# A change to a kernel

A Trainium2 kernel in raw Bass. Each change is traced through the code before it is run; then its result is given, and at the end why.

## The inputs

The reference program's inputs, by name, type and shape:

~~~text
x: float32 [128, 32, 256]
ctx_1024: float32 [128, 257, 256]
L0_xattn_Wq: float32 [256, 256]
L0_xattn_bq: float32 [256]
L0_xattn_Wk: float32 [256, 256]
L0_xattn_bk: float32 [256]
L0_xattn_Wv: float32 [256, 256]
L0_xattn_bv: float32 [256]
L0_xattn_Wo: float32 [256, 256]
L0_xattn_bo: float32 [256]
L0_attn_w_Q: float32 [256, 256]
L0_attn_w_K: float32 [256, 256]
L0_attn_w_V: float32 [256, 256]
L0_ffn_router_w: float32 [8, 256]
L0_ffn_w_gate: float32 [8, 512, 256]
L0_ffn_w_up: float32 [8, 512, 256]
L0_ffn_w_down: float32 [8, 256, 512]
L1_xattn_Wq: float32 [256, 256]
L1_xattn_Wo: float32 [256, 256]
L1_attn_W_qkv: float32 [256, 3072]
L1_attn_W_out: float32 [1024, 256]
L1_ffn_weight: float32 [256, 256]
~~~

## The kernel

This version passes the check below. Parts that the changes do not touch are left out, as marked.

~~~python
from contextlib import ExitStack
import numpy as np
import concourse.bass as bass
from concourse import mybir
F32 = mybir.dt.float32
F32R = mybir.dt.float32r
BF16 = mybir.dt.bfloat16
U32 = mybir.dt.uint32
I32 = mybir.dt.int32
ALU = mybir.AluOpType
ACT = mybir.ActivationFunctionType
AX_X = mybir.AxisListType.X
P = 128
B, T, D = 128, 32, 256
S = 257
S_EVEN = S + 1
KD = D // P
H = 16
BPG = P // T
G = B * T // P
GPS = 4
SB = -(-S // 32)
SP = SB * 32
SG = G // GPS
BPS = BPG * GPS
HPH = H // KD
XD = D // H
HG = 4
E, HID = 8, 512
# ... lines 30 to 32 left out
N_SPLIT = E * 2 * KD
N_TILES = 2 * B * T // P + E - 1
E_FIRST, E_SECOND = 3, 5
CHUNK, ROUTE_STEPS = 16, 13
READY = B - 25
D1 = 64
F1 = H * D1
QK, W_TILES = 2 * F1 // P, 3
LN_EPS = 1e-5
NEG_INF = -1e9
TABLES = {"ident": P, "pair_scale": 2, "causal": T, "cos": T, "sin": T, "ones": P, "below": P,
          "minus_half": GPS, "count": P, "from_end": 1}
# ... lines 45 to 50 stand in the diff
        self.sem, self.name, self.by = stack.enter_context(nc.semaphore(name)), name, by
        self.events = list(events)
        self.value = {e: by * (n + 1) for n, e in enumerate(self.events)}
        self.raised = 0
    def at(self, *event):
        assert self.events[self.raised] == event, (self.name, self.events[self.raised], event)
        self.raised += 1
        return self.sem, self.by
class Engine:
    def __init__(self, do):
        self.do, self.seen = do, {}
    def wait_ge(self, count, *event):
        value = count.value[event]
        if self.seen.get(count.name, 0) < value:
            self.do.wait_ge(count.sem, value)
            self.seen[count.name] = value
class Ring:
    def __init__(self, tiles):
        self.tiles, self.n, self.emptied, self.holds = tiles, 0, [None] * len(tiles), {}
    def take(self, what, count, *event):
        slot = self.n % len(self.tiles)
        self.n += 1
        before, self.emptied[slot] = self.emptied[slot], (count, *event)
        self.holds[what] = self.tiles[slot]
        return self.tiles[slot], before
    def __getitem__(self, what):
        return self.holds[what]
# ... lines 78 to 84 left out
class Signals:
    def __init__(self, nc, stack):
        def count(name, events, by=1):
            return Count(nc, stack, name, events, by)
# ... lines 89 to 95 left out
        self.w_in = {}
        for tag, names in (("x0", "kvqo"), ("s0", "qkv"), ("moe", ("router",)), ("x1", "qo"),
                           ("s1", ("qkv0", "qkv1", "qkv2", "out"))):
# ... lines 99 to 105 stand in the diff
        self.norms = {"x0": norms, "s0": norms, "x1": norms, "s1": norms, "moe": NormSignals(count, "ln_moe", ("moe",))}
        self.xT_hi, self.xT_lo = (count("xT_" + n, grid(("x0", "x1", "s1"), s, k)) for n in ("hi", "lo"))
# ... lines 108 to 111 left out
        self.k_ps, self.k = count("k_ps", between((b, k), (s, k))), count("k", between((b, k), (s, k)))
        self.v_ps = count("v_ps", grid(b, k) + grid(("s0",), s, k))
        self.v = count("v", between((b, k), (s, k)))
        self.score, self.neg_max, self.exp = count("score", cross(b)), count("neg_max", cross(b, range(2))), count("exp", cross(b, h))
# ... lines 116 to 151 left out
        self.r_qkv_ps = count("r_qkv_ps", [event for n in range(1 - GPS, G) for event in [
            *[("qk", m) for m in range((n + GPS - 1) * GPS, (n + GPS) * GPS) if m in blocks], *[("v", n, c) for c in half if n >= 0]]])
# ... lines 154 to 166 left out
def grid(*ranges):
    out = [()]
    for r in ranges:
        out = [(*head, x) for head in out for x in r]
    return out
# ... lines 172 to 175 left out
def split_product(pe, out, lhs, rhs, pieces):
    steps = []
    for k in range(pieces):
        (lh, ll), (rh, rl) = lhs(k), rhs(k)
        steps += [(lh, rh), (lh, rl), (ll, rh)]
    for n, (a, b) in enumerate(steps):
        last = pe.do.matmul(out, a, b, start=n == 0, stop=n == len(steps) - 1)
    return last
class Split:
    def __init__(self, nc, stack, name, shape, tiles=None):
        self.hi, self.lo = tiles or [stack.enter_context(nc.sbuf_tensor(f"{name}_{part}", shape, F32R)) for part in ("hi", "lo")]
    def pair(self, at):
        return at(self.hi), at(self.lo)
class Weight(Split):
    def __init__(self, nc, stack, s, tag, name, dram, stages, tiles=None):
# ... lines 191 to 196 stand in the diff
        for i, stage in enumerate(self.stages):
            sp.do.dma_start(stage[:, 0:self.columns], self.dram[:, i * self.columns:(i + 1) * self.columns]).then_inc(
                *self.s.w_in[self.tag, self.name].at(i))
    def split_hi(self, act, *some):
        for i, stage in enumerate(self.stages):
            if some and i not in some:
                continue
# ... lines 204 to 222 stand in the diff
    def __init__(self, nc, stack, s, tag, X, consts, dest, buffers=1, on_act=False, tiles=None, held=1):
        self.s, self.tag, self.X, self.consts, self.dest, self.held = s, tag, X, consts, dest, held
        self.c, self.on_act = s.norms[tag], on_act
        t = tiles or (lambda n, shape: stack.enter_context(nc.sbuf_tensor(f"ln_{n}_{tag}", shape, F32)))
# ... lines 227 to 237 left out
    def take_stats(self, dve, i, j):
        c, tag, own = self.c, self.tag, self.own(i)
        dve.do.bn_stats(self.stats[:, j, :], self.X[:, GPS * i + j, :]).then_inc(*c.stats.at(tag, i, j))
        dve.wait_ge(c.stats, tag, i, j)
        dve.do.bn_aggr(self.mv[:, own.start + j, :], self.stats[:, j, :]).then_inc(*c.aggr.at(tag, i, j))
        if j == GPS - 1:
            dve.wait_ge(c.aggr, tag, i, j)
            if self.on_act and i >= self.held:
                dve.wait_ge(c.xn if self.held > 1 else c.shift, tag, i - self.held)
            dve.do.tensor_scalar(self.var[:, own], self.mv[:, own, 1], LN_EPS, None, ALU.add).then_inc(*c.var.at(tag, i))
            if self.on_act:
                dve.do.tensor_scalar(self.minus_mean[:, own], self.mv[:, own, 0], -1.0, None, ALU.mult).then_inc(*c.mean.at(tag, i))
    def root(self, pool, i):
        c, tag, own = self.c, self.tag, self.own(i)
        pool.wait_ge(c.var, tag, i)
        if self.on_act and i >= self.held:
            pool.wait_ge(c.xn, tag, i - self.held)
        pool.do.tensor_tensor(self.rstd[:, own], self.var[:, own], self.consts["minus_half"][:, :], ALU.pow).then_inc(*c.rstd.at(tag, i))
        if self.on_act:
            pool.wait_ge(c.rstd, tag, i)
            pool.wait_ge(c.mean, tag, i)
            pool.do.tensor_tensor(self.shift[:, own], self.minus_mean[:, own], self.rstd[:, own], ALU.mult).then_inc(*c.shift.at(tag, i))
    def scale(self, dve, i):
        c, tag, first = self.c, self.tag, self.own(i).start
        dve.wait_ge(c.rstd, tag, i)
        if i >= len(self.xn):
            dve.wait_ge(c.T, tag, i - len(self.xn), KD - 1)
        for j in range(GPS):
            n = first + j
            ins = dve.do.tensor_scalar(self.rows(i)[:, j, :], self.X[:, GPS * i + j, :], self.mv[:, n, 0:1],
                                       self.rstd[:, n:n + 1], ALU.subtract, ALU.mult)
        ins.then_inc(*c.xn.at(tag, i))
    def scale_on_act(self, act, i, some=range(GPS)):
        c, tag, first = self.c, self.tag, self.own(i).start
        act.wait_ge(c.shift, tag, i)
        if i >= len(self.xn):
            act.wait_ge(c.T, tag, i - len(self.xn), KD - 1)
        for j in some:
            n = first + j
            ins = act.do.activation(self.rows(i)[:, j, :], self.X[:, GPS * i + j, :], ACT.Identity, bias=self.shift[:, n:n + 1],
                                    scale=self.rstd[:, n:n + 1])
        if some[-1] == GPS - 1:
            ins.then_inc(*c.xn.at(tag, i))
# ... lines 281 to 288 left out
        bank, emptied = ring.take(("xT", i, k), self.s.xT_lo, self.tag, i, k)
        self.turn_to(pe, i, k, bank, emptied)
    def at(self, t, i, k):
        return t[:, k, :] if t.shape[2] == GPS * P else t[:, k, i * GPS * P:(i + 1) * GPS * P]
# ... lines 293 to 300 left out
        dve.do.tensor_tensor(self.at(dest.lo, i, k), ring["xT", i, k][:, :], self.at(dest.hi, i, k).bitcast(F32),
                             ALU.subtract).then_inc(*self.s.xT_lo.at(self.tag, i, k))
    def await_turned(self, pe, i):
        pe.wait_ge(self.s.xT_hi, self.tag, i, KD - 1)
        pe.wait_ge(self.s.xT_lo, self.tag, i, KD - 1)
class Gates:
# ... lines 307 to 311 left out
    def allocate(self, nc, stack):
        self.whole = stack.enter_context(nc.sbuf_tensor("gate_whole", [P, HID], F32))
        self.hi = stack.enter_context(nc.sbuf_tensor("gate_hi", [P, HID], F32R))
# ... lines 315 to 317 left out
    def load(self, sp, p):
        e, k = divmod(p, 2 * KD)
        if p:
            sp.wait_ge(self.s.gate_left, p - 1, "lo")
        sp.do.dma_start(self.whole[:, :], self.experts[e][:, k * HID:(k + 1) * HID]).then_inc(*self.s.gate_in.at(p))
# ... lines 323 to 327 left out
    def split_lo(self, pool, p):
        pool.wait_ge(self.s.w_hi, "gate", p)
        pool.do.tensor_tensor(self.whole[:, :].bitcast(F32R), self.whole[:, :], self.hi[:, :].bitcast(F32), ALU.subtract).then_inc(
            *self.s.gate_lo.at(p))
    def leave(self, sp, p):
        e, k = divmod(p, 2 * KD)
        at = (KD * e + k % KD) * HID
# ... lines 335 to 346 left out
class Ready:
    END = 229344
    def __init__(self, nc, s, X, consts, mats):
# ... lines 350 to 355 left out
        def part(at, size, k):
            return tile[:, at:at + size].rearrange("p (k c) -> p k c", k=k)
# ... lines 358 to 361 left out
        self.ln = LayerNorm(nc, None, s, "s0", X, consts, None, 0, on_act=True, tiles=small, held=SG - 1)
        self.ln.xn.append(part(0, GPS * D, GPS))
        self.w = {"q": part(GPS * D, w, KD), "k": part(GPS * D + w, w, KD), "v": part(ctx, w, KD)}
        self.xT = part(ctx + w, KD * GPS * P, KD)
    def load(self, sp, names):
        for n in names:
            sp.do.dma_start(self.w[n], self.mats[n]).then_inc(*self.s.w_in["s0", n].at(0))
    def turn(self, pe, k, banks):
        bank, emptied = banks.take(("ready", k), self.s.t_xT, 0, k)
        self.ln.turn_to(pe, 0, k, bank, emptied)
    def keep_turned(self, act, k, banks):
        act.wait_ge(self.ln.c.T, "s0", 0, k)
        act.do.activation(self.xT[:, k, :], banks["ready", k][:, :], ACT.Copy).then_inc(*self.s.t_xT.at(0, k))
class Opening:
    EARLY = 3
    def __init__(self, nc):
# ... lines 378 to 381 left out
        self.w_in = nc.alloc_sbuf_tensor_at("w_in_first", [P, KD * D], F32, offset=self.offset + (2 * ctx + y + 6 * wide) * 4)
# ... lines 383 to 387 left out
        pieces = [split[:, i * wide:(i + 1) * wide].rearrange("p (k s) -> p k s", k=KD) for i in range(6)]
        self.ctxT = [Split(nc, None, None, None, pieces[2 * i:2 * i + 2]) for i in range(3)]
        self.stages = [loaded[:, i:i + F1] for i in (2 * ctx, 2 * ctx + F1, 0, F1, 2 * F1, 3 * F1)]
    def allocate(self, nc, stack, s, X, consts, mats):
        assert nc.sbuf_base == self.offset
        stack.enter_context(nc.sbuf_tensor("opening", [P, self.size], F32))
        split = self.split
        self.xT = Split(nc, stack, "xT_first", [P, KD, GPS * P])
# ... lines 396 to 401 stand in the diff
        sp.do.dma_start(self.w_in[:, :], w.rearrange("p a b -> p (a b)")).then_inc(*s.w_in["x1", "q"].at(0))
        for b in range(self.EARLY):
            sp.do.dma_start(self.ctx_in[0][:, b, :, :], ctx[0][:, b, :, :]).then_inc(*s.ctx_in[b % BPG].at("x1", b))
        for n in range(3):
            sp.wait_ge(s.y_left[n], max(t for t in range(N_TILES) if t % 3 == n))
        for n in range(2):
            sp.do.dma_start(self.y_in[:, n, :, :], y_out.rearrange("(n i g p) d -> n i p g d", n=2, i=SG, p=P)[n, 0]).then_inc(
                *s.y_in.at(0, n))
class CrossAttention:
    def __init__(self, nc, stack, s, tag, X, ctx, consts, mats, biases, first, share=None, y_out=None, x_left=None, gates=None, opening=None, ready=None):
# ... lines 412 to 415 left out
        def sb(name, shape, dt=F32):
            return stack.enter_context(nc.sbuf_tensor(f"{name}_{tag}", shape, dt))
        def split(name, shape):
            return Split(nc, stack, f"{name}_{tag}", shape)
        self.opening, self.ready = opening, ready
        self.xT = opening.xT if opening else split("xT", [P, KD, GPS * P])
        self.ln = LayerNorm(nc, stack, s, tag, X, consts, self.xT, on_act=bool(opening))
# ... lines 423 to 438 left out
        self.w = {n: Weight(nc, stack, s, tag, n, mats[n], [opening.w_in if opening else sb(f"w_in_{n}", [P, KD * D])])
# ... lines 440 to 443 left out
        self.bq = sb("bq", [P, KD, 2]) if biases else None
        self.v_out = [nc.dram_tensor(f"v_out{i}_{tag}", (P, HG * SB * (XD + 1)), F32, kind="Internal").ap()
                      for i in range(4)] if self.v_is_k else None
        self.y_in = opening.y_in if opening else None
        self.ps = stack.enter_context(nc.psum_tensor(f"ps_score_{tag}", [P, HG, 512], F32))
        self.banks = Ring([stack.enter_context(nc.psum_tensor(f"ps_{i}_{tag}", [P, 512], F32)) for i in range(3)])
        self.ps_v = stack.enter_context(nc.psum_tensor(f"ps_v_{tag}", [P, 2, HG, XD + 1], F32))
        assert not ready or nc.sbuf_base <= ready.limit
    def sync(self, sp):
# ... lines 453 to 484 left out
        def load_y(i, some=("x", 0, 1)):
# ... lines 486 to 516 left out
        for i in range(B + 1):
# ... lines 518 to 531 left out
            if self.gates:
                piece = self.gates.step(i, 0)
                if piece is not None:
                    self.gates.load(sp, piece)
                piece = self.gates.step(i, 2)
                if piece is not None:
                    self.gates.leave(sp, piece)
            if self.ready and i in (B - 6, B - 2):
                sp.wait_ge(s.ctx_hi, tag, i + 1)
                sp.wait_ge(s.ctx_lo, tag, i + 1)
                self.ready.load(sp, "qk" if i == B - 6 else "v")
# ... lines 543 to 550 stand in the diff
            bank, emptied = banks.take(("q", n, m), s.q, tag, n, m, 1)
            self.ln.await_turned(pe, n)
            if emptied:
                pe.wait_ge(*emptied)
            w["q"].await_split(pe)
            split_product(pe, bank[:, :], lambda k: w["q"].part(k, m * P, (m + 1) * P),
                          lambda k: self.xT.pair(lambda t: t[:, k, :]), KD).then_inc(*s.q_ps.at(tag, n, m))
        def project_k(b, m):
# ... lines 559 to 562 left out
            w["k"].await_split(pe)
            if emptied:
                pe.wait_ge(*emptied)
            split_product(pe, bank[:, 0:S_EVEN], lambda k: w["k"].part(k, m * P, (m + 1) * P),
                          lambda k: self.ctxT[b % 3].pair(lambda t: t[:, k, 0:S_EVEN]), KD).then_inc(*s.k_ps.at(tag, b, m))
        def project_v(b, j):
# ... lines 569 to 572 left out
            w["v"].await_split(pe)
            if emptied:
                pe.wait_ge(*emptied)
            split_product(pe, bank[:, 0:S_EVEN], lambda k: w["v"].part(k, j * P, (j + 1) * P),
                          lambda k: self.ctxT[b % 3].pair(lambda t: t[:, k, 0:S_EVEN]), KD).then_inc(*s.v_ps.at(b, j))
# ... lines 578 to 605 left out
        def project_out(a):
            out = [banks.take(("o", 2 * a + c), s.x_out, tag, 2 * a + c) for c in range(2)]
            pe.wait_ge(s.attn, tag, 4 * a + 3)
            pe.wait_ge(s.w_in[tag, "o"], 0)
# ... lines 610 to 629 left out
        for i in range(B + self.lag + 4):
# ... lines 631 to 633 left out
            if 0 <= i - self.lag < B:
                weigh_v(i - self.lag)
# ... lines 636 to 641 stand in the diff
                        project_v(i + 2, half)
                for m in range(KD):
                    project_k(i + 2, m)
# ... lines 645 to 650 stand in the diff
                self.ln.turn(pe, n, j - 8, banks)
            if self.opening and n == SG and j in (8, 9):
# ... lines 653 to 657 left out
    def scalar(self, act):
        s, tag, banks = self.s, self.tag, self.banks
        def q(n, m):
# ... lines 661 to 665 left out
            for x in range(2):
                act.do.activation(self.q[n % 2][:, m, :, x, :], banks["q", n, m][:, :].rearrange("p (s q) -> p s q", q=T),
                                  ACT.Identity, bias=self.bq[:, m, x:x + 1] if self.biases else 0.0,
                                  scale=self.consts["pair_scale"][:, x:x + 1]).then_inc(*s.q.at(tag, n, m, x))
        def ctx_hi(b):
            g, j = b // BPG, b % BPG
            act.wait_ge(s.ctx_in[b % BPG], tag, b)
            if b >= 3:
                act.wait_ge(s.k_ps, tag, b - 3, KD - 1)
            act.do.activation(self.ctxT[b % 3].hi[:, :, 0:S], self.ctx_in[g % 2][:, j, :, :], ACT.Copy).then_inc(
# ... lines 676 to 714 left out
        for piece in range(KD):
# ... lines 716 to 719 left out
        for i in range(B + self.lag + 4):
# ... lines 721 to 728 left out
            if self.gates:
                piece = self.gates.step(i, 1)
                if piece is not None:
                    self.gates.split_hi(act, piece)
            if i + 2 < B:
# ... lines 734 to 739 stand in the diff
            if self.opening and n == SG and j in (8, 9):
                act.wait_ge(s.q_ps, tag, SG - 1, KD - 1)
                self.opening.ln.keep_hi(act, 0, j - 8, banks)
# ... lines 743 to 748 stand in the diff
            if n < SG and j in (12, 13):
                q(n, j - 12)
    def vector(self, dve):
        s, tag, banks = self.s, self.tag, self.banks
        def find_max(b, half):
            dve.wait_ge(s.score, tag, b)
            if b >= 2:
                dve.wait_ge(s.exp, tag, b - 2, HG - 1)
            r = slice(2 * half, 2 * half + 2)
            dve.do.tensor_reduce(self.neg_max[b % 2][:, r], self.ps[:, r, 0:S], AX_X, ALU.max, negate=True).then_inc(
# ... lines 759 to 774 left out
        def turn_prob(b):
            dve.wait_ge(s.exp, tag, b, HG - 1)
# ... lines 777 to 846 left out
        for piece in range(KD):
            self.ln.keep_lo(dve, 0, piece, banks)
        for i in range(B + self.lag + 4):
# ... lines 850 to 873 left out
            if self.opening and (i == 4 or j == 12 and n + 1 < SG):
                ahead = 1 if i == 4 else n + 1
                dve.wait_ge(s.y_added, ahead)
                for group in range(GPS):
                    self.ln.take_stats(dve, ahead, group)
# ... lines 879 to 881 left out
            if self.opening and n == SG:
# ... lines 883 to 896 stand in the diff
                self.ready.ln.scale(dve, 0)
            if self.ready and 0 <= i - READY < (SG - 1) * GPS:
                group, of = divmod(i - READY, GPS)
                dve.wait_ge(s.x_bias, tag, i - READY)
                self.ready.ln.take_stats(dve, group, of)
# ... lines 902 to 907 left out
    def gpsimd(self, pool):
        s, tag = self.s, self.tag
        def ctx_lo(b):
            g, j = b // BPG, b % BPG
            pool.wait_ge(s.ctx_in[b % BPG], tag, b)
            if b >= 3:
                pool.wait_ge(s.k_ps, tag, b - 3, KD - 1)
            pool.wait_ge(s.ctx_hi, tag, b)
            pool.do.tensor_tensor(self.ctxT[b % 3].lo[:, :, 0:S], self.ctx_in[g % 2][:, j, :, :],
                                  self.ctxT[b % 3].hi[:, :, 0:S].bitcast(F32), ALU.subtract).then_inc(*s.ctx_lo.at(tag, b))
# ... lines 918 to 942 left out
        for i in range(B + self.lag + 4):
# ... lines 944 to 946 left out
            if self.gates:
                piece = self.gates.step(i, 1)
                if piece is not None:
                    self.gates.split_lo(pool, piece)
            if not self.opening and n < SG and j == 5:
# ... lines 952 to 959 stand in the diff
                add_y(1, j)
# ... lines 961 to 972 left out
class SelfSoftmax:
    def __init__(self, s, order, tiles, score, scale, bound):
        self.s, self.order, self.t, self.score, self.scale, self.bound = s, order, tiles, score, scale, bound
# ... lines 976 to 979 left out
    def scores(self, pe, g, q_k):
# ... lines 981 to 987 left out
        ins.then_inc(*s.s_score.at("s1", g))
# ... lines 989 to 1047 left out
        at, self.free = self.free, self.free + -(-int(np.prod(shape[1:])) * 4 // 32) * 32
# ... lines 1049 to 1055 left out
        self.ln, self.w = ready.ln, ready.w
        self.ln.xn.append(sb("ln_xn1", [P, GPS, D]))
        self.xT = [ready.xT, sb("xT1", [P, KD, GPS * P])]
# ... lines 1059 to 1066 left out
        self.ps = stack.enter_context(nc.psum_tensor("ps_score_s0", [P, HG, 512], F32))
# ... lines 1068 to 1082 left out
        bank, emptied = banks.take(("xT", i, k), self.s.t_xT, i, k)
# ... lines 1084 to 1089 left out
    def project(self, pe, i, name, m, banks):
        bank, emptied = banks.take((name, i, m), self.s.t_kept[name], "s0", i, m)
        pe.wait_ge(self.s.t_xT, i, KD - 1)
        pe.wait_ge(self.s.w_in["s0", name], 0)
        if emptied:
            pe.wait_ge(*emptied)
        for k in range(KD):
            ins = pe.do.matmul(bank[:, :], self.w[name][:, k, m * P:(m + 1) * P], self.xT[i % 2][:, k, :], start=k == 0, stop=k == KD - 1)
        ins.then_inc(*self.s.t_ps[name].at("s0", i, m))
# ... lines 1099 to 1189 left out
        self.ln = LayerNorm(nc, stack, s, "moe", X, consts, None, 2, on_act=True)
        self.xT = [sb(f"xT{i}", [P, KD, GPS * P]) for i in range(2)]
# ... lines 1192 to 1194 left out
    def load(self, sp):
        sp.wait_ge(self.s.v_zero, "s0")
        sp.do.dma_start(self.router[:, :, 0:E], self.mats["router"]).then_inc(*self.s.w_in["moe", "router"].at(0))
# ... lines 1198 to 1204 left out
    def scale(self, act, i):
        if i >= 2:
            act.wait_ge(self.s.xn_left[i % 2], i - 2, "xn")
        self.ln.scale_on_act(act, i)
    def turn(self, pe, i, k, banks):
        bank, emptied = banks.take(("rows", i, k), self.s.m_xT, i, k)
# ... lines 1211 to 1218 left out
        bank, emptied = banks.take(("logit", i), s.route, i, 0)
# ... lines 1220 to 1289 left out
    def count(self, pe, i, banks):
        bank, emptied = banks.take(("count", i), self.s.plan, "placed", i)
        pe.wait_ge(self.s.route, i, ROUTE_STEPS - 1)
        if emptied:
            pe.wait_ge(*emptied)
        out = bank[:, 0:(GPS + 1) * E]
        for d in range(GPS + 1):
            ins = pe.do.matmul(out, (self.ones if d else self.below)[:, :],
                               self.both[:, i, GPS - d:2 * GPS + 1 - d, :].rearrange("p g e -> p (g e)"), start=d == 0, stop=d == GPS)
        ins.then_inc(*self.s.counted.at(i))
# ... lines 1300 to 1316 left out
        self.banks = Ring([stack.enter_context(nc.psum_tensor(f"ps_{i}_s0", [P, 512], F32)) for i in range(2)])
# ... lines 1318 to 1330 left out
        for g, now, j, after, rows, routed in self.steps():
# ... lines 1332 to 1348 left out
        a, router, banks = self.self, self.router, self.banks
# ... lines 1350 to 1352 left out
        for g, now, j, after, rows, routed in self.steps():
# ... lines 1354 to 1377 left out
        a, router, banks = self.self, self.router, self.banks
# ... lines 1379 to 1383 left out
        for g, now, j, after, rows, routed in self.steps():
# ... lines 1385 to 1404 left out
        a, router, banks = self.self, self.router, self.banks
# ... lines 1406 to 1412 left out
        for g, now, j, after, rows, routed in self.steps():
# ... lines 1414 to 1448 left out
        for g, now, j, after, rows, routed in self.steps():
# ... lines 1450 to 1455 left out
class Experts:
    def __init__(self, nc, stack, s, X, consts, gates, routed, places, w, xn_out, y_out, load_next):
# ... lines 1458 to 1464 left out
        self.w, self.gate_hi = w.tile, stack.enter_context(nc.sbuf_tensor("w_hi_moe", [P, E * W_GATE], F32R))
# ... lines 1466 to 1470 left out
        self.pair, self.over = sb("pair", [P, N_TILES]), sb("over", [P, N_TILES])
        self.to_pair, self.from_token = sb("to_pair", [P, N_TILES], U32), sb("from_token", [P, N_TILES], U32)
        self.x_in = [sb(f"x_in{i}", [P, D]) for i in range(4)]
        with ExitStack() as planning:
            def scratch(name, shape, dt=F32):
                return planning.enter_context(nc.sbuf_tensor(f"{name}_moe", shape, dt))
# ... lines 1477 to 1487 left out
        self.banks = Ring([ps(str(i)) for i in range(4)])
# ... lines 1489 to 1492 left out
        s, banks = self.s, self.banks
# ... lines 1494 to 1571 left out
        s, banks = self.s, self.banks
# ... lines 1573 to 1600 left out
        s, banks = self.s, self.banks
# ... lines 1602 to 1609 left out
            dve.do.tensor_scalar(self.ends[1][:, E:], total, 1.0 / P, (P / 2 - 0.5) / P, ALU.mult, ALU.add).then_inc(*s.plan.at("tiles"))
            dve.wait_ge(s.plan, "tiles")
# ... lines 1612 to 1637 left out
            tiles = self.consts["count"][0:1, 0:N_TILES].unsqueeze(2).to_broadcast([1, N_TILES, E])
# ... lines 1639 to 1665 left out
            dve.do.tensor_tensor(self.pair[:, :], self.over[:, :], code[:, 0:N_TILES], ALU.subtract).then_inc(*s.plan.at("pair"))
# ... lines 1667 to 1674 left out
        dve.do.tensor_copy(self.numbers[:, :], self.consts["count"][:, :]).then_inc(*s.plan.at("zero"))
# ... lines 1676 to 1730 left out
class BitLinear:
    def __init__(self, nc, stack, s, X, consts, weight, banks, out):
        self.s, self.X, self.consts, self.weight, self.banks, self.out = s, X, consts, weight, banks, out
# ... lines 1734 to 1737 left out
        self.wscale, self.inv_scale = sb("scale", [P, 1]), sb("inv_scale", [P, 1])
        self.wq = sb("wq", [P, KD * D], BF16)
# ... lines 1740 to 1744 left out
    def load(self, sp):
        sp.do.dma_start(self.w32[:, :], self.weight.rearrange("p a b -> p (a b)")).then_inc(*self.s.bit_w_in.at())
# ... lines 1747 to 1750 left out
        bank, emptied = self.banks.take("bit_w", self.s.bit_w, 1)
# ... lines 1752 to 1771 left out
    def take_stats(self, dve, g):
        s = self.s
        dve.wait_ge(s.s_x1, g)
        dve.do.bn_stats(self.stats[:, g, :], self.X[:, g, :]).then_inc(*s.bit_stats.at(g))
        dve.wait_ge(s.bit_stats, g)
        dve.do.bn_aggr(self.mv[:, g, :], self.stats[:, g, :]).then_inc(*s.bit_aggr.at(g))
        if g % GPS == GPS - 1:
            sg = slice(g - GPS + 1, g + 1)
            dve.wait_ge(s.bit_aggr, g)
            dve.do.tensor_scalar(self.minus_mean[:, sg], self.mv[:, sg, 0], -1.0, None, ALU.mult)
            dve.do.tensor_scalar(self.var[:, sg], self.mv[:, sg, 1], LN_EPS, None, ALU.add).then_inc(*s.bit_var.at(g // GPS))
    def root(self, pool, i):
        sg = slice(i * GPS, (i + 1) * GPS)
        pool.wait_ge(self.s.bit_var, i)
        pool.do.tensor_tensor(self.rstd[:, sg], self.var[:, sg], self.consts["minus_half"][:, :], ALU.pow).then_inc(
            *self.s.bit_rstd.at(i, "rstd"))
        pool.wait_ge(self.s.bit_rstd, i, "rstd")
        pool.do.tensor_tensor(self.shift[:, sg], self.minus_mean[:, sg], self.rstd[:, sg], ALU.mult).then_inc(
            *self.s.bit_rstd.at(i, "shift"))
    def scale_on_act(self, act, i):
        s, xn = self.s, self.xn[i % 2]
        act.wait_ge(s.bit_rstd, i, "shift")
        if i >= 2:
            act.wait_ge(s.bit_T, (i - 1) * GPS - 1)
        for j in range(GPS):
            g = i * GPS + j
            ins = act.do.activation(xn[:, j, :], self.X[:, g, :], ACT.Identity, bias=self.shift[:, g:g + 1],
                                    scale=self.rstd[:, g:g + 1])
        ins.then_inc(*s.bit_xn.at(i))
# ... lines 1801 to 1822 left out
        bank, emptied = self.banks.take(("z", g), self.s.bit_zT, g)
# ... lines 1824 to 1836 left out
        bank, emptied = self.banks.take(("bit_y", g), self.s.bit_x, g)
# ... lines 1838 to 1848 left out
        dve.do.scalar_tensor_tensor(out=self.X[:, g, :], in0=self.banks["bit_y", g][:, 0:D], scalar=self.back[:, g:g + 1],
                                    in1=self.X[:, g, :], op0=ALU.mult, op1=ALU.add).then_inc(*self.s.bit_x.at(g))
class SelfAttention1:
    def __init__(self, nc, stack, s, X, consts, mats, out, opening):
        self.s, self.X, self.consts = s, X, consts
        tag = self.tag = "s1"
        def sb(name, shape, dt=F32):
            return stack.enter_context(nc.sbuf_tensor(f"{name}_{tag}", shape, dt))
        self.xT = [opening.xT, Split(nc, stack, f"xT1_{tag}", [P, KD, GPS * P])]
        self.ln = opening.ln
# ... lines 1859 to 1861 left out
        self.v = opening.stages[0:2]
        self.t = softmax_tiles(sb, [opening.stages[i][:, c:c + H * T] for i in (4, 5) for c in (0, H * T)])
        attnT = nc.alloc_sbuf_tensor_at("attnT_s1", [P, 2 * F1], F32R, offset=opening.offset)
# ... lines 1865 to 1872 stand in the diff
        self.bit = BitLinear(nc, stack, s, X, consts, mats["bit"], self.banks, out)
        flat = lambda a: a[:, :, :].rearrange("p a b -> p (a b)")
        self.wqkv = [opening.wq, *opening.wkv]
        for i in (1, 2):
            self.wqkv[i].hi, self.wqkv[i].lo = [stack.enter_context(nc.sbuf_tensor(f"w_qkv{i}_s1_{part}", [P, KD * F1], F32R))
                                                for part in ("hi", "lo")]
        self.wout = Weight(nc, stack, s, tag, "out", mats["out"], [flat(a) for a in self.bit.xn])
# ... lines 1880 to 1883 left out
    def cell(self, m):
        n, part, a = m // QK, m % QK // GPS, m % GPS
        return self.cells[:, a * GPS:(a + 1) * GPS, part, :] if n % 2 else self.cells[:, a * GPS + part, :, :]
    def cell_of(self, g, m):
        n, of, part, a = g // GPS, g % GPS, m // GPS, m % GPS
# ... lines 1889 to 1891 left out
    def steps(self):
        for g in range(1 - GPS, G + 2 + 2 * GPS):
            n, part = divmod(g + GPS - 1, GPS)
            done, jd = divmod(g - GPS - 2, GPS)
# ... lines 1896 to 1901 stand in the diff
            for m in self.blocks(g):
# ... lines 1903 to 1908 left out
            if 0 <= last < G and last % GPS == GPS - 1:
                self.bit.store(sp, last // GPS)
        sp.wait_ge(s.stored, SG - 1)
    def tensor(self, pe):
        s, tag, banks = self.s, self.tag, self.banks
# ... lines 1914 to 1919 stand in the diff
            self.wqkv[i].await_split(pe)
            split_product(pe, bank[:, :], lambda k: self.wqkv[i].part(k, c * P, (c + 1) * P),
                          lambda k: self.xT[n % 2].pair(lambda a: a[:, k, :]), KD).then_inc(*s.r_qkv_ps.at("qk", m))
        def project_v(g, c):
            n, j = g // GPS, g % GPS
            bank, emptied = banks.take(("v", g, c), s.s_v, tag, g, c)
            self.ln.await_turned(pe, n)
            if emptied:
                pe.wait_ge(*emptied)
            self.wqkv[2].await_split(pe)
            split_product(pe, bank[:, :], lambda k: self.xT[n % 2].pair(lambda a: a[:, k, j * P:(j + 1) * P]),
                          lambda k: self.wqkv[2].part(k, c * 512, (c + 1) * 512), KD).then_inc(*s.r_qkv_ps.at("v", g, c))
# ... lines 1932 to 1934 left out
        def project_out(g):
# ... lines 1936 to 1940 left out
            self.wout.await_split(pe)
            split_product(pe, bank[:, 0:D], lambda k: self.attnT.pair(lambda a: a[:, k * P:(k + 1) * P]),
                          lambda k: self.wout.part(k, 0, D), F1 // P).then_inc(*s.a_o_ps.at(g))
        for g, now, before, out, n, part, done, jd, last in self.steps():
# ... lines 1945 to 1970 left out
    def scalar(self, act):
        s, tag, banks = self.s, self.tag, self.banks
        def prepare(i):
            for k in range(KD):
                if i >= 2:
                    act.wait_ge(s.r_qkv_ps, "v", (i - 1) * GPS - 1, self.NB - 1)
                self.ln.keep_hi(act, i, k, banks, self.xT[i % 2])
        def keep_v(g, c):
            act.wait_ge(s.r_qkv_ps, "v", g, c)
# ... lines 1980 to 1983 left out
        def attn_hi(g, c):
# ... lines 1985 to 1987 left out
            act.do.activation(self.attn_part(self.attnT.hi, c), self.out_part(c), ACT.Copy).then_inc(*s.a_hi.at(g, c))
        for w in self.wqkv[1:]:
            w.split_hi(act)
        for g, now, before, out, n, part, done, jd, last in self.steps():
# ... lines 1992 to 2003 left out
            if n < SG and part == 3:
# ... lines 2005 to 2011 stand in the diff
        def prepare(i):
            for k in range(KD):
                if i >= 2:
                    dve.wait_ge(s.r_qkv_ps, "v", (i - 1) * GPS - 1, self.NB - 1)
                self.ln.keep_lo(dve, i, k, banks, self.xT[i % 2])
        def rotate(m):
            by_batch = lambda a: a.rearrange("p (n q) -> p n q", q=T)
            n, part, bank = m // QK, m % QK // GPS, banks["qk", m]
            dve.wait_ge(s.r_qkv_ps, "qk", m)
            if n:
                dve.wait_ge(s.s_score, tag, (n - 1) * GPS + part)
# ... lines 2023 to 2029 left out
        def attn_lo(g, c):
            dve.wait_ge(s.s_pv, tag, g)
            if g:
                dve.wait_ge(s.a_o_ps, g - 1)
# ... lines 2034 to 2043 stand in the diff
            if before:
# ... lines 2045 to 2058 stand in the diff
                self.bit.quantise(dve, done)
            if 0 <= done < SG and jd == 2:
                self.bit.round_z(dve, done)
            if n < SG and part == 3:
# ... lines 2063 to 2069 left out
            if 0 <= last < G:
                self.bit.add(dve, last)
    def gpsimd(self, pool):
        s = self.s
        def rotate(m):
            e, cell = m % W_TILES, self.cell(m)
# ... lines 2076 to 2085 stand in the diff
def build(nc, a, out):
    with ExitStack() as stack:
        def sb(name, shape):
            return stack.enter_context(nc.sbuf_tensor(name, shape, F32))
# ... lines 2090 to 2097 left out
        pe, dve, act, pool, sp = Engine(nc.tensor), Engine(nc.vector), Engine(nc.scalar), Engine(nc.gpsimd), Engine(nc.sync)
# ... lines 2099 to 2106 left out
        def run(stage):
            with nc.Block() as block:
                @block.tensor
                def _(eng):
# ... lines 2111 to 2113 left out
                def _(eng):
# ... lines 2115 to 2117 left out
                def _(eng):
# ... lines 2119 to 2121 left out
                def _(eng):
# ... lines 2123 to 2125 left out
                def _(eng):
# ... lines 2127 to 2134 left out
        opening = Opening(nc)
# ... lines 2136 to 2167 left out
        "count": np.tile(rows, (P, 1)),
# ... lines 2169 to 2179 left out
    piece, row = np.arange(KD)[:, None], np.arange(P)[None, :]
# ... lines 2181 to 2216 left out
~~~

## The check

Each version is built for the chip and then run in the instruction-level simulator with its race detector on. The run must end, and the outputs must be finite and agree with the reference within bounds. A version can fail by a data race, a semaphore race, a deadlock, NaN or inf, wrong values, a read of memory that it has not written, or a refusal by the build. The simulator fills memory that was never written with NaN and refuses most reads of bytes that still belong to an earlier tile.

## Change 1, to the kernel above

~~~diff
--- before.py
+++ after.py
@@ -45,6 +45,7 @@
 ROUND = 1.5 * 2.0 ** 23
 STAGES = ("x0", "s0", "moe", "x1", "s1")
 CROSS = ("x0", "x1")
+POOL_SPLIT = (("s1", "qkv0"), ("s1", "qkv2"), ("s1", "out"))
 SELF = ("s0", "s1")
 class Count:
     def __init__(self, nc, stack, name, events, by=1):
@@ -99,7 +100,8 @@
             for n in names:
                 self.w_in[tag, n] = count(f"w_in_{tag}_{n}", [(i,) for i in range(pieces_of(tag, n))], 16)
         pieces = [(tag, n, i) for tag, n in self.w_in if n not in ("o", "router") and tag != "s0" for i in range(pieces_of(tag, n))]
-        self.w_lo, self.gate_lo = count("w_lo", pieces), count("gate_lo", grid(range(N_SPLIT)))
+        self.w_lo = count("w_lo", [piece for piece in pieces if piece[:2] not in POOL_SPLIT])
+        self.gate_lo = count("gate_lo", grid(range(N_SPLIT)) + [piece for piece in pieces if piece[:2] in POOL_SPLIT])
         later = [n for n, piece in enumerate(pieces) if piece[0] != "x0"][0]
         self.w_hi = count("w_hi", pieces[:later] + grid(("gate",), range(N_SPLIT)) + pieces[later:])
         norms = NormSignals(count, "ln", ("x0", "s0", "x1", "s1"))
@@ -191,6 +193,7 @@
         shape = list(dram.shape)
         super().__init__(nc, stack, f"w_{name}_{tag}", [P, int(np.prod(shape[1:]))], tiles)
         self.s, self.tag, self.name, self.stages, self.width = s, tag, name, stages, shape[2]
+        self.lo_done = s.gate_lo if (tag, name) in POOL_SPLIT else s.w_lo
         self.dram = dram.rearrange("p a b -> p (a b)")
         self.columns = int(np.prod(shape[1:])) // len(stages)
     def load(self, sp):
@@ -204,19 +207,19 @@
             c = slice(i * self.columns, (i + 1) * self.columns)
             act.wait_ge(self.s.w_in[self.tag, self.name], len(self.stages) - 1)
             act.do.activation(self.hi[:, c], stage[:, 0:self.columns], ACT.Copy).then_inc(*self.s.w_hi.at(self.tag, self.name, i))
-    def split_lo(self, dve, *some):
+    def split_lo(self, engine, *some):
         for i, stage in enumerate(self.stages):
             if some and i not in some:
                 continue
             c = slice(i * self.columns, (i + 1) * self.columns)
-            dve.wait_ge(self.s.w_in[self.tag, self.name], len(self.stages) - 1)
-            dve.wait_ge(self.s.w_hi, self.tag, self.name, i)
-            dve.do.tensor_tensor(self.lo[:, c], stage[:, 0:self.columns], self.hi[:, c].bitcast(F32), ALU.subtract).then_inc(
-                *self.s.w_lo.at(self.tag, self.name, i))
+            engine.wait_ge(self.s.w_in[self.tag, self.name], len(self.stages) - 1)
+            engine.wait_ge(self.s.w_hi, self.tag, self.name, i)
+            engine.do.tensor_tensor(self.lo[:, c], stage[:, 0:self.columns], self.hi[:, c].bitcast(F32), ALU.subtract).then_inc(
+                *self.lo_done.at(self.tag, self.name, i))
     def await_split(self, pe):
         last = len(self.stages) - 1
         pe.wait_ge(self.s.w_hi, self.tag, self.name, last)
-        pe.wait_ge(self.s.w_lo, self.tag, self.name, last)
+        pe.wait_ge(self.lo_done, self.tag, self.name, last)
     def part(self, k, c0, c1):
         return self.pair(lambda t: t[:, k * self.width + c0:k * self.width + c1])
 class LayerNorm:
@@ -396,6 +399,11 @@
         self.ln = LayerNorm(nc, stack, s, "s1", X, consts, self.xT, on_act=True)
         self.wq = Weight(nc, stack, s, "s1", "qkv0", mats[0], self.stages[0:2], [split[:, i * KD * F1:(i + 1) * KD * F1] for i in range(2)])
         self.wkv = [Weight(nc, stack, s, "s1", f"qkv{i}", mats[i], self.stages[2 * i:2 * i + 2], (None, None)) for i in (1, 2)]
+    def project(self, pe, s, c, bank):
+        self.ln.await_turned(pe, 0)
+        self.wq.await_split(pe)
+        split_product(pe, bank, lambda k: self.wq.part(k, c * P, (c + 1) * P),
+                      lambda k: self.xT.pair(lambda a: a[:, k, :]), KD).then_inc(*s.r_qkv_ps.at("qk", c))
     def load(self, sp, s, X, x_left, w, ctx, y_out):
         sp.wait_ge(s.up_ps, N_TILES - 1)
         sp.do.dma_start(X[:, 0:GPS, :], x_left[:, 0:GPS, :]).then_inc(*s.y_in.at(0, "x"))
@@ -543,8 +551,7 @@
         if self.opening:
             sp.wait_ge(s.ctx_hi, tag, B - 1)
             sp.wait_ge(s.ctx_lo, tag, B - 1)
-            for w in self.opening.wkv:
-                w.load(sp)
+            self.opening.wkv[0].load(sp)
     def tensor(self, pe):
         s, tag, w, banks = self.s, self.tag, self.w, self.banks
         def project_q(n, m):
@@ -636,6 +643,9 @@
             a, rest = divmod(i - self.lag - 9, BPS // 2)
             if not rest and a >= 0 and self.opening:
                 project_out(a)
+            if self.opening and 0 <= i - B - 1 < 2:
+                pe.wait_ge(s.exp, tag, B - 1, HG - 1)
+                self.opening.project(pe, s, i - B - 1, self.ps[:, i - B - 1, :])
             if i + 2 < B:
                 if not self.v_is_k:
                     for half in range(2):
@@ -645,6 +655,8 @@
             p, odd = divmod(i - self.lag - 2, 2)
             if not odd and 0 <= p < B // 2:
                 turn_weighed(p)
+            if self.opening and 0 <= i - B - 3 < 2:
+                self.opening.project(pe, s, i - B - 1, self.ps[:, i - B - 1, :])
             if not rest and a >= 0 and not self.opening:
                 project_out(a)
             if n < SG and j in (8, 9):
@@ -734,6 +746,8 @@
                 k(i + 2)
             if self.opening and n < SG and j in (6, 7):
                 self.ln.scale_on_act(act, n, range(2 * (j - 6), 2 * (j - 6) + 2))
+            if self.opening and n == SG and j in (6, 7):
+                self.opening.ln.scale_on_act(act, 0, range(2 * (j - 6), 2 * (j - 6) + 2))
             if n < SG and j in (8, 9):
                 act.wait_ge(s.q_ps, tag, n - 1, KD - 1)
                 self.ln.keep_hi(act, n, j - 8, banks)
@@ -743,6 +757,8 @@
             if self.opening and 0 <= i - (B - 2) < 2:
                 act.wait_ge(s.k_ps, tag, B - 1, KD - 1)
                 self.opening.wq.split_hi(act, i - (B - 2))
+            if self.opening and i == B + 4:
+                self.opening.ln.scale_on_act(act, 1)
             if self.ready and 0 <= i - (B - 2) < KD:
                 act.wait_ge(s.ctx_lo, tag, B - 1)
                 self.ready.keep_turned(act, i - (B - 2), banks)
@@ -883,14 +899,12 @@
                 if j == 4:
                     for group in range(GPS):
                         self.opening.ln.take_stats(dve, 0, group)
-                if j == 7:
-                    self.opening.ln.scale(dve, 0)
                 if j in (8, 9):
                     dve.wait_ge(s.q_ps, tag, SG - 1, KD - 1)
                     self.opening.ln.keep_lo(dve, 0, j - 8, banks)
-            if self.opening and 0 <= i - B < 2:
-                dve.wait_ge(s.k_ps, tag, B - 1, KD - 1)
-                self.opening.wq.split_lo(dve, i - B)
+            if self.opening and i == B + 1:
+                for group in range(GPS):
+                    self.opening.ln.take_stats(dve, 1, group)
             if self.ready and i == B - 6:
                 dve.wait_ge(s.ctx_hi, tag, B - BPG - 1)
                 dve.wait_ge(s.ctx_lo, tag, B - BPG - 1)
@@ -952,8 +966,13 @@
                 self.ln.root(pool, n)
             if self.opening and (i == 5 or j == 13 and n + 1 < SG):
                 self.ln.root(pool, 1 if i == 5 else n + 1)
-            if self.opening and n == SG and j == 6:
+            if self.opening and n == SG and j == 5:
                 self.opening.ln.root(pool, 0)
+            if self.opening and 0 <= i - B < 2:
+                pool.wait_ge(s.k_ps, tag, B - 1, KD - 1)
+                self.opening.wq.split_lo(pool, i - B)
+            if self.opening and i == B + 2:
+                self.opening.ln.root(pool, 1)
             if self.ready and 0 <= i - READY < (SG - 1) * GPS and (i - READY) % GPS == GPS - 1:
                 self.ready.ln.root(pool, (i - READY) // GPS)
             if n == 1 and j < 4 and self.opening:
@@ -1865,8 +1884,8 @@
         self.attnT = Split(nc, None, None, None, [attnT[:, i * F1:(i + 1) * F1] for i in range(2)])
         self.R = R = P // D1
         order = HeadOrder(R, lambda r, n: n * R + r)
+        self.banks = Ring([stack.enter_context(nc.psum_tensor(f"ps_{i}_{tag}", [P, 512], F32)) for i in range(4)])
         halves = stack.enter_context(nc.psum_tensor(f"ps_halves_{tag}", [P, BPG, 512], F32))
-        self.banks = Ring([stack.enter_context(nc.psum_tensor(f"ps_{i}_{tag}", [P, 512], F32)) for i in range(4)])
         self.out = halves[:, :, 256:512].rearrange("p b (n q) -> p b n q", q=T)
         self.soft = SelfSoftmax(s, order, self.t, halves[:, 0:R, 0:order.NH * T].rearrange("p r (n q) -> p r n q", q=T),
                                 D1 ** -0.5, consts["causal"][:, :])
@@ -1896,6 +1915,7 @@
             yield g, 0 <= g < G, 1 <= g <= G, 2 <= g < G + 2, n + 1, part, done, jd, g - GPS - 5
     def sync(self, sp):
         s = self.s
+        self.wqkv[2].load(sp)
         self.wout.load(sp)
         self.bit.load(sp)
         for g, now, before, out, n, part, done, jd, last in self.steps():
@@ -1914,6 +1934,8 @@
         def project(m):
             n, i, c = m // QK, m % QK // (QK // 2), m % (QK // 2)
             bank, emptied = banks.take(("qk", m), s.r_w, m)
+            if m < len(banks.tiles):
+                return
             self.ln.await_turned(pe, n)
             if emptied:
                 pe.wait_ge(*emptied)
@@ -2005,7 +2027,7 @@
                 prepare(n)
             if 0 <= last < G:
                 self.bit.keep_turned(act, last)
-            if n < SG and part == 2:
+            if 1 < n < SG and part == 2:
                 self.ln.scale_on_act(act, n)
     def vector(self, dve):
         s, tag, banks = self.s, self.tag, self.banks
@@ -2034,10 +2056,8 @@
             dve.wait_ge(s.a_hi, g, c)
             dve.do.tensor_tensor(self.attn_part(self.attnT.lo, c), self.out_part(c), self.attn_part(self.attnT.hi, c).bitcast(F32),
                                  ALU.subtract).then_inc(*s.a_lo.at(g, c))
-        self.wqkv[1].split_lo(dve)
         for g, now, before, out, n, part, done, jd, last in self.steps():
             if g == 1:
-                self.wout.split_lo(dve)
                 self.bit.sum_rows(dve)
             if g == 2:
                 self.bit.quantise_weight(dve)
@@ -2045,14 +2065,14 @@
                 self.soft.mask(dve, g - 1)
             for m in self.blocks(g):
                 rotate(m)
-            if g == -1:
-                self.wqkv[2].split_lo(dve)
+            if g == 1 - GPS:
+                self.wqkv[1].split_lo(dve)
             if out:
                 attn_lo(g - 2, 1)
                 attn_lo(g - 2, 0)
             if before:
                 self.soft.divide(dve, g - 1)
-            if n < SG and part < 2:
+            if 1 < n < SG and part < 2:
                 for i in (2 * part, 2 * part + 1):
                     self.ln.take_stats(dve, n, i)
             if 0 <= done < SG and jd == 1:
@@ -2076,10 +2096,13 @@
             pool.wait_ge(s.r_w, m)
             pool.wait_ge(s.r_moved[e], m, 1)
             pool.do.tensor_tensor(cell, cell, self.moved[e][:, :].rearrange("p (g q) -> p g q", g=GPS), ALU.add).then_inc(*s.r_rot.at(m))
+        self.wqkv[2].split_lo(pool)
         for g, now, before, out, n, part, done, jd, last in self.steps():
+            if g == 1:
+                self.wout.split_lo(pool)
             for m in self.blocks(g):
                 rotate(m)
-            if n < SG and part == 1:
+            if 1 < n < SG and part == 1:
                 self.ln.root(pool, n)
             if 0 <= g - 3 < G and (g - 3) % GPS == GPS - 1:
                 self.bit.root(pool, (g - 3) // GPS)
~~~

### Trace

1. The hunks, in order.
 - `POOL_SPLIT` names three s1 weights whose low part is to be counted by `gate_lo`.
 - `Signals`: `w_lo` loses those pieces; `gate_lo` appends them after `grid(range(N_SPLIT))`.
 - `Weight`: `lo_done` is chosen; `split_lo` takes any engine; `await_split` waits on `lo_done`.
 - `Opening.project`: a q projection into a given bank, incrementing `r_qkv_ps`.
 - Cross `sync`: only `wkv[0]` is loaded.
 - Cross `tensor`: projections at i = B+1..B+4 into `self.ps[:, 0..3, :]`.
 - Cross `scalar`: `scale_on_act` for group 0 at n == SG, j 6 and 7, and for group 1 at i == B+4.
 - Cross `vector`: `scale` and the `wq` low split go; stats of group 1 come at i == B+1.
 - Cross `gpsimd`: root 0 at j 5, `wq` low split at B and B+1, root 1 at B+2.
 - s1 PSUM: the four ring banks are allocated before `halves`.
 - s1 `sync` loads `wqkv[2]`; `project` returns early for m < 4; scaling, stats and roots are limited to n > 1; `wqkv[2]` and `wout` low splits go to GpSimd and `wqkv[1]`'s moves to g == 1-GPS.

2. Event order of `gate_lo`. `pieces` follows the order of `w_in`: x0, x1, then s1 qkv0, qkv1, qkv2, out. The appended events are qkv0, qkv2, out. GpSimd issues the gate pieces in stage x0 (`self.gates`), then `wq` pieces 0 and 1, then `wqkv[2]` before the s1 loop, then `wout` at g == 1. The orders match, and every incrementing instruction is on GpSimd. `Gates.split_lo` uses integer `p` with `.at(p)`, event `(p,)`; grid gives `(p,)`. The s1 events are `(tag, name, i)`, and `at(self.tag, self.name, i)` matches.

3. Event order of `w_lo`. What remains is x0, x1, then s1 qkv1, all on VectorE. `moe` has only the router, which is excluded. The assertion holds. `w_hi` is untouched: `wq.split_hi`, then `self.wqkv[1:]` hi in order, both on ScalarE, then out in left-out code. These orders were already so.

4. `GPS*SG` constants: G = 128*32/128 = 32, SG = 8, BPG = 4, BPS = 16, B = 128. In the cross loop n and j come from a left-out line; `n == SG, j == 4` fits n = i//16 + 1, so n == 8 at i = 112..127. Then j 4 is i 116, j 5 is 117, j 6 and 7 are 118 and 119, j 8 and 9 are 120 and 121.
 `take_stats(dve,0,group)` at i 116, `root(pool,0)` at 117, scaling at 118, 119, turn at 120. `LayerNorm` s1 has `on_act=True`, so `c.mean` and `c.shift` are incremented; were they already? `scale` was used before for group 0 while root's `on_act` branch ran regardless. `scale_on_act` waits `c.shift`, and `xn` is incremented once, when `some[-1] == 3`, as ScalarE. Previously `xn` mixed VectorE and ScalarE increments in s1, now only one engine raises it there. No event is lost.

5. Does anything on VectorE need the removed `scale`'s wait on `rstd`? The stats of group 1 write `mv[:, own]`. With buffers=1 and `held=1`, `own(i)` is on a left-out line. `take_stats(1, 3)` has `if self.on_act and i >= self.held: dve.wait_ge(c.shift, tag, 0)` before the write of `var`, `minus_mean`. `bn_stats` writes `self.stats[:, j]`, whose earlier reader `bn_aggr` is on VectorE, and its count was waited. `bn_aggr` writes `mv`, read for group 0 by `var` and `minus_mean` on VectorE; ScalarE reads only `shift` and `rstd`. The earlier VectorE reads have the same pattern as x1's groups. `root(1)` waits `xn` 0 before rewriting `rstd`, closed.

6. Does X hold group 1 when stats are taken at i = B+1 = 129? In x1, X group 1 receives the attention output through `project_out` and the add. Project_out(a) runs when i - lag - 9 = 8a; a counts half groups or so: `a` uses BPS//2 = 8, with banks 2a+c, so X rows 2a, 2a+1. Group 1 rows 4..7 are a = 2, 3, at i = lag+33, long before 129. VectorE's or other engine's bias/add is left out, but group 0 was read at i 116 on the same footing. Does `take_stats` lack a wait for the add? If the add is on VectorE, its completion before the stats read needs order, and `dve.wait_ge` at lines 850-881 may hold one. Line 881 neighbourhood is unseen; x_out events advance on VectorE and later waits by PE on emptied banks are ordered transitively: PE's later use of those banks waits for `x_out`, and VectorE waits for PE's later results. Closed for a VectorE add.
 ScalarE reading X group 1 at B+4 waits `shift` 1, which follows `var`, after the stats read. Ordered.

7. `xn` buffer at B+4: `i >= len(self.xn)` with buffers=1 gives `act.wait_ge(c.T, "s1", 0, KD-1)`, raised by `turn` at j 8, 9 of n == SG (i 120, 121). It is reached. Does the s1 `tensor` stage turn group 1 next? `prepare`/turn of n=1 is unchanged and waits `xn` 1. Scaling at s1 for n = 1 is skipped, as are stats and root. Indices continue at 2: part 0 and 1 at n == 2. Since n starts at 0+1 in `steps` (`n + 1` yielded), g = 1-GPS gives n = 1 and g = 1 gives n = 2. Good.

8. Are the `xn` tile bytes still used in x1? `ln.xn` for s1 was allocated before and used for group 0 from i 119. Unchanged lifetime.

9. The projections into `self.ps`. `i - B - 1` for i = 129, 130 gives banks 0 and 1; for i = 131, 132, `i - B - 1` = 2, 3. Together c = 0..3, events ("qk", 0..3). In `project`, c = m % (QK//2); QK = 2*1024/128 = 16, so c = m % 8 and `i` (weight) = m % 16 // 8 = 0: `wq`. m 0..3 all use wqkv[0], matching. `r_qkv_ps` begins at n = 1-GPS = -3 with m in 0..3. Order holds.

10. Who else touches `ps` then? Scores of b = 127 are read by `exp` (ScalarE) and `find_max` (VectorE). The wait on `exp` B-1, HG-1 covers exp; exp waits on neg_max, so the max reads are done. But `ps` has 4 banks and `exp` has `cross(b, h)`; per h over HG. Do `turn_prob` or `turn_weighed` write into `ps`? Their destination lines are left out. The placement of the second pair after `turn_weighed(p)`, and of the first before it, suggests banks 2 and 3 may be used by transposes until the end.
 With waits: the second pair has no wait of its own other than `await_turned` and `await_split`. `turn_weighed(p)` fires at even i - lag - 2; last p = 63 at i = lag+128. The loop ends at B+lag+3. `exp` was already waited at i 129 by the same engine, covering all four banks of score. `ps_v` holds the weighed output, a separate bank.

11. Does the exp wait at i = 129 deadlock? Scores of 127 are issued by i ≈ 127 or 128, since weigh_v(b) is at i = b+lag with lag ≥ 1. Loop bound B+lag+4 > i = 132 requires lag ≥ 1. For turned and split: `wq` low split is on GpSimd at i 128 and 129 with both hi parts at ScalarE i 126, 127. ScalarE and GpSimd wait for `k_ps` 127, issued at i 125, and for the weight's load, GpSimd also for `w_hi`. No cycle.

12. Bank identity across stages. s1 now allocates ps_0..3 first, hence banks 0..3, where `ps` sits if `ps_score_x1` was the first PSUM allocation of x1; it is `[P, HG, 512]`, 4 banks, ahead of `banks` and `ps_v`. m = 0..3 take slots 0..3. VectorE reads `banks["qk", m]` after `r_qkv_ps`. x1's totals are 4+3+1 = 8 banks; `ps_v` is 2*4*17*4 = 544 bytes, one bank. s1: 4+4 = 8.
 In s1 other `take`s before m=3? The turn of group 1 takes ring slots; steps at g=-3 run blocks first presumably; the project loop takes m order per `blocks(g)`. If blocks(-3) is m 0..3, slots 0..3 match. `r_qkv_ps` lists m range((n+3)*4, ...) at n=-3: 0..3. Consistent.

13. Early return skips `ln.await_turned(pe, 0)` and `await_split` of wq; later m = 4..7 perform them. Fine. Does it skip `emptied`? First uses have None. 

14. Loads. `wqkv[2]` now loads at s1 sync start: its stages are `stages[4:6]` = loaded at 2*F1, 3*F1, the ctx area. `self.t` softmax tiles also use stages 4 and 5. Softmax writes begin at g = 0 or later; GpSimd's low split of `wqkv[2]` reads them. Previously VectorE did the split at g == -1, before mask at g ≥ 1, in program order; the exp on ScalarE writes the softmax tile. Now who orders it? The scores wait on q and k rotation, whose GpSimd `rotate` add comes after the low split on the GpSimd queue, `r_rot` increments after it, and PE's scores wait on rotated cells. ScalarE/VectorE wait on the score. GpSimd's eight cores each run in order, and the instruction's completion precedes the later one's. Closed.

15. `v = opening.stages[0:2]` are `wq` stages (w_in area: 2*ctx, 2*ctx+F1). Writers keep v after `r_qkv_ps` "v" that awaits all. `wkv[0]` is i=1 with stages 2:4. `wqkv[1]` low split moves after rotate at g == -3: rotate(0..3) on VectorE waits `r_qkv_ps` qk m ≤ 3, done in x1. Then PE at g=-2 needs m 4..7 (wq), and m 8.. needs the split. No cycle. rotation outputs `cells`/`moved` may alias opening memory; rotate waits on qk 0..3, and `rotate` previously ran before m 8 as well. stages 2:4 are loaded[0:2*F1].

16. `attnT` sits at `opening.offset`, 2*F1 columns of F32R = 2048 words: the start of `loaded`, stages 2 and 3 (0, F1)! That is `wqkv[1]`'s staging. attn_lo at g ≥ 2; `split_lo` at g=-3 on VectorE, earlier. Closed through the scores. `wqkv[2]` hi/lo and `wout` tiles: `wout` stages are `bit.xn`; its GpSimd split at g == 1 reads them; `bit.scale_on_act` writes xn[0] after `bit_rstd` from GpSimd, later on that queue. Closed by `bit.root` at g=6 after it.

17. Deadlock with `wout`: GpSimd at g==1 waits `w_hi` out. ScalarE's hi split of out is left out (lines 1992-2003), likely at g == 1 or earlier. ScalarE at g before that waits on what? At its g == 1 it may first do exp of g 0 or keep_v. GpSimd's rotates up to g=0 already issued. VectorE issues its g==1 steps without wout. PE's g=1 scores etc. need group rotations issued earlier. If hi comes within ScalarE's g 1 after exp of g=0, that needs only GpSimd g ≤ 0. No cycle shown.

18. `bit.sum_rows` or `softmax` on VectorE losing the `w_hi` out wait: bit work has its own counts. `wqkv` low tiles at s1: GpSimd writes w_qkv2 lo, newly allocated; the Block boundary orders it. At x1, `w_lo` of qkv0 goes to `split` in opening, which overlaps ctxT? `pieces = split[:, i*wide...]`, ctxT; the wait on `k_ps` B-1 covers reads by PE, and GpSimd's own ctx_lo writes. ScalarE's ctx_hi is covered by k_ps. Kept.

19. `r_qkv_ps` in x1: increments by PE only. ScalarE at B+4 is within the loop if lag ≥ 1; GpSimd's B+2 root waits `var` 1 (VectorE B+1) and `xn` 0. VectorE's stats at B+1 wait for `shift` 0 and for VectorE's own counts. s1's `ln` state is shared.

20. The forecast: every visible order closes. The riskiest new access is the PE write of `ps` banks 0..3 carried into s1, closed by `pe.wait_ge(s.exp, tag, B - 1, HG - 1)` and the allocation swap. Transposes hidden in left-out lines and aliasing leave some doubt. A pass is expected.

Verdict before the run: it passes the check (chance of passing: 77 in 100).

### Result

The version read memory that it had not written, or went out of bounds.

~~~text
RuntimeError: Attempt to read data for psum tensor ps_0_s1 (id: 24) accessed memory that's potentially conflicting with
  - ps_score_x1 (line 456, 
~~~

## Trying a fix

The message, cut after `line 456,`, says that a read through `ps_0_s1` met bytes that still belong to `ps_score_x1`. Change 1 makes x1 call `self.opening.project` with `self.ps[:, i - B - 1, :]`, so the products for m 0 to 3 are written through x1's score tensor. In s1, `if m < len(banks.tiles): return` skips the write, yet `take` has put fresh tensors under `("qk", m)`, and the readers use those. Moving `self.banks` ahead of `halves` matches addresses, not ownership. The early return set it off. The repair can supply one tensor that lives through both stages. `Opening.allocate` already makes `xT_first` for x1 and s1 on a stack that likely spans both, so the four banks belong there. All four slots get the same cure.

~~~diff
--- before.py
+++ after.py
@@ -397,4 +397,5 @@
         split = self.split
         self.xT = Split(nc, stack, "xT_first", [P, KD, GPS * P])
+        self.ps = stack.enter_context(nc.psum_tensor("ps_first", [P, HG, 512], F32))
         self.ln = LayerNorm(nc, stack, s, "s1", X, consts, self.xT, on_act=True)
         self.wq = Weight(nc, stack, s, "s1", "qkv0", mats[0], self.stages[0:2], [split[:, i * KD * F1:(i + 1) * KD * F1] for i in range(2)])
@@ -454,5 +455,5 @@
                       for i in range(4)] if self.v_is_k else None
         self.y_in = opening.y_in if opening else None
-        self.ps = stack.enter_context(nc.psum_tensor(f"ps_score_{tag}", [P, HG, 512], F32))
+        self.ps = opening.ps if opening else stack.enter_context(nc.psum_tensor(f"ps_score_{tag}", [P, HG, 512], F32))
         self.banks = Ring([stack.enter_context(nc.psum_tensor(f"ps_{i}_{tag}", [P, 512], F32)) for i in range(3)])
         self.ps_v = stack.enter_context(nc.psum_tensor(f"ps_v_{tag}", [P, 2, HG, XD + 1], F32))
@@ -1885,5 +1886,5 @@
         self.R = R = P // D1
         order = HeadOrder(R, lambda r, n: n * R + r)
-        self.banks = Ring([stack.enter_context(nc.psum_tensor(f"ps_{i}_{tag}", [P, 512], F32)) for i in range(4)])
+        self.banks = Ring([opening.ps[:, i, :] for i in range(HG)])
         halves = stack.enter_context(nc.psum_tensor(f"ps_halves_{tag}", [P, BPG, 512], F32))
         self.out = halves[:, :, 256:512].rearrange("p b (n q) -> p b n q", q=T)
~~~

Writes in x1 and reads in s1 now go through `ps_first`, so no foreign owner is left. The space stays at eight banks: 4 + 3 + 1 in x1 and 4 + 4 in s1. New risks are that left-out code calls `Opening.allocate` while the experts still hold PSUM, or uses a ring tile in a way that a slice does not allow. A later fault of the change may also have been hidden. A pass is more likely than not. Chance of passing: 77 in 100.

The patched version passed the check.

The run confirms that one tensor held over both stages clears the refusal, and that `Opening.allocate` can hold four more PSUM banks, which the try had inferred from left-out lines. The patch cures the broken ownership: the early projections no longer rely on two allocations that coincide. It adds no wait, and the instructions likely use the same addresses as before. If so, a chip would run the same program as with change 1 alone, and the patch only satisfies the simulator's check of which tensor owns the bytes. The patched version was not run on a chip. The three hunks were tested only together.

## Why change 1 failed

The rule comes from the check's statement: most reads of bytes that still belong to an earlier tile are refused, whatever the address. Before the change, s1's `project` wrote each product into the ring tile that it had just taken, so writer and reader shared a tensor.

On a chip the bits would likely be right: if both allocations start at the same bank, PSUM data stays across stages. The Trainium skill's PSUM page states that nothing resets data within a process. Not run.

The trace in hindsight. Step 12 went wrong. It found "`ps_0..3` first, hence banks 0..3, where `ps` sits" and closed on equal addresses, and step 20 named the access riskiest yet "closed" by the allocation swap. The question left out was through which tensor the bytes had been written, though the check as stated refuses most reads of bytes of an earlier tile.

Step 9 matched events, not tensors. Step 13 called the early return fine after looking only at its waits.

Step 14 places the `wqkv[2]` stages correctly, at 2*F1 and 3*F1. Its claim that GpSimd's later completion covers the earlier one also holds. Consecutive Pool instructions are no barrier between cores, but the Trainium skill's GPSIMD page says that each core starts its share of the next instruction only after finishing its own share of this one, and that an instruction completes only when all eight cores are done. The patched version keeps that order, and it passed.

Step 15 misplaces `stages[0:2]` in a "w_in area": `w_in_first` is allocated at `2 * ctx + y + 6 * wide`, while those stages begin at `2 * ctx` of `loaded`, likely the y area. The slip has no part in this failure.

To carry over. When a result is handed from one stage to the next through PSUM, check that writer and reader use one tensor that stays allocated across both; equal bank numbers from a reordered allocation do not satisfy this simulator.
